# A change to a kernel

A Trainium2 kernel in Tile. Each change is traced through the code before it is run; then its result is given, and at the end why.

## The inputs

From the reference program:

~~~python
kernel_name = 'mk_xattn_seq_d1_seqx_r4_64a91f'
~~~

The reference program's inputs, by name, type and shape:

~~~text
x: float32 [16, 112, 320]
ctx_2048: float32 [16, 375, 512]
fside_S_0: float32 [112]
L0_xattn_W_q: float32 [320, 320]
L0_xattn_W_k: float32 [512, 320]
L0_xattn_W_v: float32 [512, 320]
L0_xattn_W_k_ip: float32 [512, 320]
L0_xattn_W_v_ip: float32 [512, 320]
L0_xattn_W_out: float32 [320, 320]
L0_xattn_b_out: float32 [320]
~~~

## The kernel

This version passes the check below.

~~~python
from contextlib import ExitStack
import concourse.bass as bass
import concourse.tile as tile
from concourse import mybir
from concourse.masks import make_identity
from concourse._compat import with_exitstack
F32 = mybir.dt.float32
F32R = mybir.dt.float32r
BF16 = mybir.dt.bfloat16
F16 = mybir.dt.float16
AF = mybir.ActivationFunctionType
ALU = mybir.AluOpType
AX = mybir.AxisListType
PSUM = bass.MemoryType.PSUM
S, C, E, H, DH = 112, 320, 512, 20, 16
TT, NI = 371, 4
TP = TT + 1
XW = NI + TP
EK = E // 128
HT = ((0, 0, 128, 0, 0, 8), (1, 0, 128, 64, 0, 8), (2, 0, 32, 0, 8, 2), (2, 32, 32, 64, 8, 2))
CK = ((0, 128), (1, 128), (2, 64))
T0 = (0, 116, 244)
TN = (116, 128, 127)
TE = (116, 244, 372)
US = 264
UO = DH + NI
UW = 2 * US + UO + TE[2]
MC = 4
LEAD = 10
STEP = 860.0
KR = 64
XO = C + KR
PW = 372
EPS = 1e-12
@with_exitstack
def xattn_kernel(ctx: ExitStack, tc: tile.TileContext, x, xT, cT, ipT, ipN, fs,
                 wq, wk, wvk, wki, wvi, wo, bo, msk, one, out):
    nc = tc.nc
    NB = x.shape[0]
    NH = NB * H
    NTOK = ipN.shape[0]
    pe, act, dve, pool, sp = nc.tensor, nc.scalar, nc.vector, nc.gpsimd, nc.sync
    cp = ctx.enter_context(tc.tile_pool(name="cp", bufs=1))
    p1 = ctx.enter_context(tc.tile_pool(name="p1", bufs=1))
    p2 = ctx.enter_context(tc.tile_pool(name="p2", bufs=2))
    p3 = ctx.enter_context(tc.tile_pool(name="p3", bufs=3))
    dram = ctx.enter_context(tc.tile_pool(name="dram", bufs=1, space=bass.MemoryType.DRAM))
    psS = ctx.enter_context(tc.tile_pool(name="psS", bufs=2, space=PSUM))
    psT = ctx.enter_context(tc.tile_pool(name="psT", bufs=2, space=PSUM))
    psZ = ctx.enter_context(tc.tile_pool(name="psZ", bufs=2, space=PSUM))
    psM = psT
    psA = ctx.enter_context(tc.tile_pool(name="psA", bufs=2, space=PSUM))
    todo = {}
    now = [0]
    def at(delay, eng, fn):
        todo.setdefault((now[0] + delay, eng), []).append(fn)
    def run(eng):
        for fn in todo.pop((now[0], eng), []):
            fn()
    moves = []
    def restack(n=3):
        for _ in range(min(n, len(moves))):
            moves.pop(0)()
    def run_all():
        while todo:
            for eng in "avp":
                run(eng)
            restack(99)
            now[0] += 1
    class Chain:
        LAG = {"vv": 0, "va": 1, "vm": 2, "vp": 2, "av": 1, "am": 2, "aa": 0, "ma": 0, "mv": 0, "mm": 0,
               "pv": 2, "pp": 1, "pm": 1, "ap": 1, "mp": 1, "pa": 1}
        def __init__(self):
            self.ops, self.ready, self.last = [], 0, None
        def add(self, *ops):
            if not self.ops:
                self.last = None
            self.ops.extend(ops)
        def take(self, eng):
            if not self.ops or self.ops[0][0] != eng:
                return None
            if self.last and now[0] < self.last[1] + self.LAG[self.last[0] + eng]:
                return None
            op = self.ops.pop(0)
            op[1]()
            self.last = (eng, now[0])
            return op[2] if len(op) > 2 else 0
        def drain(self):
            while self.ops:
                self.ops.pop(0)[1]()
    mq, gq, dq = Chain(), Chain(), Chain()
    def trickle(n=1):
        for _ in range(n):
            for q in (mq, gq, dq):
                if q.take("v") is not None:
                    break
    def pA():
        return psA.tile([128, 512], F32, tag="A", name="pa")
    def pM():
        return psM.tile([128, 512], F32, tag="T", name="pm")
    def pcopy(dst, src):
        pool.tensor_scalar(dst, src, 1.0, 1.0, ALU.mult, ALU.mult)
    def slot(u):
        return u[:, 0:3 * US].rearrange("p (k w) -> p k w", w=US)[:, :, 0:DH]
    ident = cp.tile([128, 128], F32, name="ident")
    make_identity(nc, ident)
    identh = cp.tile([128, 128], F16, name="identh")
    dve.tensor_copy(identh, ident)
    half = cp.tile([128, H], F32, name="half")
    dve.memset(half, 0.5)
    KS = [cp.tile([128, H // 2, XW], F16, name=f"KS{i}") for i in range(2)]
    QS = [cp.tile([128, H // 2 * S + 16], F16, name=f"QS{i}") for i in range(2)]
    QV = [t[:, 0:H // 2 * S].rearrange("p (h s) -> p h s", s=S) for t in QS]
    PL = [cp.tile([128, 3, 128], BF16, name=f"PL{i}") for i in range(4)]
    U = [[cp.tile([128, 2, UW], F32R, name=f"U{i}{j}") for j in range(2)] for i in range(2)]
    XX = [[cp.tile([128, EK, XO + XW], F32R, name=f"XX{i}{j}") for j in range(2)] for i in range(2)]
    PN = cp.tile([128, (LEAD + 2) * PW], F32, name="PN")
    Ub = [[cp.tile([128, UW], BF16, name=f"Ub{i}{j}") for j in range(2)] for i in range(2)]
    def ones(j):
        for p in (48, 112):
            sp.dma_start(KS[j][p:p + 3], one.rearrange("p (h t) -> p h t", t=XW))
    def fill_constants():
        for t in QS:
            dve.memset(t[:, H // 2 * S:], 0.0)
        for t in PL:
            dve.memset(t[:, :, S:128], 0.0)
        for i in range(2):
            dve.memset(U[i][0][:, :, UO + TE[0]:US].bitcast(F32), 0.0)
            dve.memset(Ub[i][0][:, UO + TE[0]:US], 0.0)
    def load(w, o, q=sp, k0=0, k1=9):
        rows, n = w.shape
        parts = []
        for k in range(k0, min(k1, -(-rows // 128)), 2):
            m = min(2, rows // 128 - k)
            raw = PN[:, o:o + 2 * n].rearrange("p (k c) -> p k c", c=n)
            o += 2 * n
            if m > 0:
                q.dma_start(raw[:, 0:m], w[128 * k:128 * (k + m)].rearrange("(k p) c -> p k c", p=128))
                parts.append((raw[:, 0:m], k, k + m, 128))
            else:
                r = rows - 128 * k
                q.dma_start(raw[0:r, 0], w[128 * k:rows])
                parts.append((raw[0:r, 0:1], k, k + 1, r))
        return parts
    def parts_of(parts, hi, lo, engs):
        for j, (raw, k0, k1, p) in enumerate(parts):
            e = engs[j]
            act.copy(hi[0:p, k0:k1], raw)
            e.tensor_tensor(lo[0:p, k0:k1], raw, hi[0:p, k0:k1].bitcast(F32), ALU.subtract)
    WQh, WQl = (cp.tile([128, 3, C], F32R, name=f"wq{j}") for j in range(2))
    WKh, WKl = (cp.tile([128, EK, 256], F32R, name=f"wk{j}") for j in range(2))
    WOh, WOl = (cp.tile([128, 3, C], F32R, name=f"wo{j}") for j in range(2))
    fst = cp.tile([S, 1], F32, name="fst")
    bob = cp.tile([S, C], F32, name="bob")
    mskt = cp.tile([80, C], F32, name="mskt")
    iph = cp.tile([128, EK, NTOK], F32R, name="iph")
    ipl = cp.tile([128, EK, NTOK], F32R, name="ipl")
    kip = cp.tile([128, 2, 2, NTOK], F16, name="kip")
    kipr = cp.tile([128, NTOK], F16, name="kipr")
    vipd = dram.tile([NTOK, C], F32, name="vipd")
    def image_keys(ipTt, parts):
        for mt in range(3):
            ps = pA()
            n = 0
            for raw, k0, k1, _ in parts:
                for k in range(k0, k1):
                    pe.matmul(ps[:, 0:NTOK], raw[:, k - k0, 128 * mt:128 * mt + 128], ipTt[:, k], start=n == 0, stop=n == EK - 1)
                    n += 1
            if mt < 2:
                act.copy(kip[:, mt, 0], ps[:, 0:NTOK])
                dve.tensor_tensor(kip[:, mt, 1], ps[:, 0:NTOK], kip[:, mt, 0], ALU.subtract)
            else:
                act.copy(kipr, ps[:, 0:NTOK])
                dve.tensor_tensor(kipr[KR:128], ps[KR:128, 0:NTOK], kipr[KR:128], ALU.subtract)
    def image_norm(ipNt):
        ss = cp.tile([NTOK, 1], F32, name="ss")
        ipj = p2.tile([NTOK, E], F32, tag="V", name="ipj")
        dve.scalar_tensor_tensor(out=ipj, in0=ipNt, scalar=1.0, in1=ipNt, op0=ALU.mult, op1=ALU.mult, accum_out=ss)
        pool.tensor_tensor(ss, ss, half[0:NTOK, 0:1], ALU.pow)
        dve.tensor_scalar(ss, ss, EPS, None, ALU.max)
        dve.reciprocal(ss, ss)
        dve.tensor_scalar(ipj, ipNt, ss, None, ALU.mult)
        pt = pA()
        for k in range(EK):
            pe.transpose(pt[:, k * NTOK:(k + 1) * NTOK], ipj[:, k * 128:(k + 1) * 128], ident[0:NTOK, 0:NTOK])
        ptv = pt[:, 0:EK * NTOK].rearrange("p (k t) -> p k t", k=EK)
        act.copy(iph, ptv)
        dve.tensor_tensor(ipl, ptv, iph.bitcast(F32), ALU.subtract)
    def image_values(ipTt, parts):
        ps = pA()
        n = 0
        for raw, k0, k1, _ in parts:
            for k in range(k0, k1):
                pe.matmul(ps[0:NTOK, 0:C], ipTt[:, k], raw[:, k - k0], start=n == 0, stop=n == EK - 1)
                n += 1
        vip = p1.tile([NTOK, C], F32, tag="vbd", name="vip")
        act.copy(vip, ps[0:NTOK, 0:C])
        sp.dma_start(out=vipd, in_=vip)
    V, QP, RAW, XR, XS = {}, {}, {}, {}, {}
    NM, LS, IPS, ZT, QQ, RL, N2 = {}, {}, {}, {}, {}, {}, {}
    PF, PH, SP_, ZP, TPs = {}, {}, {}, {}, {}
    ready = set()
    seen = {"T": -1, "Z": -1, "K": -1, "R": -1, "U": -1, "M": -1}
    def fetch_ctx(b):
        for k in range(EK):
            raw = p1.tile([128, TP], F32, tag="craw", name="craw", bufs=4)
            sp.dma_start(raw, cT[b, 128 * k:128 * k + 128])
            RAW[b, k] = raw
    def fetch_x(g):
        w = min(2, NB - 2 * g) * S
        raw = p1.tile([128, 3, 2 * S], F32, tag="xr", name="xr")
        sp.dma_start(raw[:, 0:2, 0:w], xT[0:256, 2 * g * S:2 * g * S + w].rearrange("(k p) t -> p k t", p=128))
        sp.dma_start(raw[0:64, 2, 0:w], xT[256:320, 2 * g * S:2 * g * S + w])
        XR[g] = raw
    def qsplit(g):
        w = min(2, NB - 2 * g) * S
        raw = XR.pop(g)
        xh = p1.tile([128, 3, 2 * S], F32R, tag="xh", name="xh")
        xl = p1.tile([128, 3, 2 * S], F32R, tag="xl", name="xl")
        XS[g] = xh, xl
        for k0, k1, p in ((0, 2, 128), (2, 3, 64)):
            at(0, "a", lambda k0=k0, k1=k1, p=p: act.copy(xh[0:p, k0:k1, 0:w], raw[0:p, k0:k1, 0:w]))
            at(0, "v", lambda k0=k0, k1=k1, p=p: dve.tensor_tensor(
                xl[0:p, k0:k1, 0:w], raw[0:p, k0:k1, 0:w], xh[0:p, k0:k1, 0:w].bitcast(F32), ALU.subtract))
        at(0, "p", lambda: ready.add(("x", g)))
    open_ = [0]
    def close():
        open_[0] -= 1
    def qproj(g):
        w = min(2, NB - 2 * g) * S
        while ("x", g) not in ready:
            yield -1
        xh, xl = XS.pop(g)
        QP[g] = qp = p1.tile([128, 3, 2, 2 * S], F16, tag="qp", name="qp")
        for mt, m in CK:
            while open_[0] > 1:
                yield -1
            open_[0] += 1
            ps = pA()
            n = 0
            for k, p in CK:
                for a, b in ((WQh, xh), (WQl, xh), (WQh, xl)):
                    pe.matmul(ps[0:m, 0:w], a[0:p, k, 128 * mt:128 * mt + m], b[0:p, k, 0:w], start=n == 0, stop=n == 8)
                    n += 1
                    yield 105
            def evac(mt=mt, m=m, ps=ps):
                q1, q2 = (qp[0:m, mt, j, 0:w] for j in range(2))
                at(0, "a", lambda: act.activation(q1, ps[0:m, 0:w], AF.Copy, scale=0.25))
                at(0, "v", lambda: dve.scalar_tensor_tensor(out=q2, in0=ps[0:m, 0:w], scalar=0.25, in1=q1,
                                                            op0=ALU.mult, op1=ALU.subtract))
                at(0, "v", close)
            evac()
    def qstack(b):
        qp, c0 = QP[b // 2], (b % 2) * S
        assert seen["T"] >= H * (b - 1) - 1
        for mt, p0, n, r0, h0, nh in HT:
            for r, c in enumerate((0, 0, 1)):
                moves.append(lambda mt=mt, p0=p0, n=n, r=r0 + 16 * r, c=c, h0=h0, nh=nh: sp.dma_start(
                    out=QV[b % 2][r:r + 16, h0:h0 + nh], in_=qp[p0:p0 + n, mt, c, c0:c0 + S]))
    def split(b, k):
        Xh, Xl = (t[:, :, XO:XO + XW] for t in XX[b % 2])
        raw = RAW.pop((b, k))
        e, n = ((pool, "p") if k % 2 else (dve, "v"))
        at(0, "a", lambda: act.copy(Xh[:, k, NI:XW], raw))
        at(0, n, lambda: e.tensor_tensor(Xl[:, k, NI:XW], raw, Xh[:, k, NI:XW].bitcast(F32), ALU.subtract))
        if k == 0:
            at(0, "a", lambda: act.copy(Xh[:, :, 0:NI], iph[:, :, NI * b:NI * b + NI]))
            at(0, "v", lambda: dve.tensor_copy(Xl[:, :, 0:NI], ipl[:, :, NI * b:NI * b + NI].bitcast(F32)))
        at(0, "p", lambda: ready.add((b, k)))
        if k == EK - 1 and b + 1 < NB:
            at(2, "p", lambda: fetch_ctx(b + 1))
    def kvg(b):
        while seen["T"] < H * (b - 1) - 1:
            yield -1
        XXh, XXl = XX[b % 2]
        Xh, Xl = (t[:, :, XO:XO + XW] for t in XX[b % 2])
        if b > 0:
            qstack(b)
        def stack(kps, mt, done):
            assert seen["T"] >= H * (b - 1) - 1
            for mt_, p0, n, r0, h0, nh in HT:
                if mt_ != mt:
                    continue
                for r, c in ((0, 0), (2, 0), (1, 1)):
                    moves.append(lambda p0=p0, n=n, r=r0 + 16 * r, c=c, h0=h0, nh=nh: sp.dma_start(
                        out=KS[b % 2][r:r + 16, h0:h0 + nh, :], in_=kps[c][p0:p0 + n]))
            if done:
                moves.append(lambda: seen.update({done: b}))
        for mt in range(2):
            while open_[0] > 1:
                yield -1
            open_[0] += 1
            ps = pA()
            n = 0
            for k in range(EK):
                while (b, k) not in ready:
                    yield -1
                for a, x_ in ((WKh, Xh), (WKl, Xh), (WKh, Xl)):
                    pe.matmul(ps[:, 0:TP], a[:, k, 128 * mt:128 * mt + 128], x_[:, k, NI:XW], start=n == 0, stop=n == 11)
                    n += 1
                    yield 158
            def evac(mt=mt, ps=ps):
                kp = p2.tile([128, 2, XW], F16, tag="kp", name="kp")
                k1, k2 = (kp[:, j, NI:XW] for j in range(2))
                at(0, "a", lambda: act.copy(k1, ps[:, 0:TP]))
                at(0, "v", lambda: dve.tensor_tensor(k2, ps[:, 0:TP], k1, ALU.subtract))
                at(0, "v", close)
                at(0, "v", lambda: dve.tensor_copy(kp[:, :, 0:NI], kip[:, mt, :, NI * b:NI * b + NI]))
                at(0, "p", lambda: stack([kp[:, j] for j in range(2)], mt, "K" if mt else None))
            evac()
        yield 0
        while seen["Z"] < H * (b - 1) - 1:
            yield -1
        V[b] = Vt = p2.tile([128, 3, C], F32, tag="V", name="V")
        krt = p1.tile([128, 3, 2 * KR], F16, tag="krt", name="krt")
        u, ub = U[b % 2][0], Ub[b % 2][0]
        if b + 1 < NB:
            split(b + 1, 0)
        for t in range(3):
            if t == 1 and b % 2 and b + 1 < NB:
                qsplit((b + 1) // 2)
            if t == 2 and b % 2 and b + 1 < NB:
                yield from qproj((b + 1) // 2)
                if b + 3 < NB:
                    at(2, "p", lambda: fetch_x((b + 3) // 2))
            c0, w = NI + T0[t], NI + TE[t]
            for o, e in ((0, XO + w),) if t == 0 else ((XO, XO + w), (0, XO)):
                while open_[0] > 1:
                    yield -1
                open_[0] += 1
                ps = pA()
                n = 0
                for k in range(EK):
                    for a, x_ in ((Xh, XXh), (Xh, XXl), (Xl, XXh)):
                        pe.matmul(ps[:, 0:e - o], a[:, k, c0:c0 + 128], x_[:, k, o:e], start=n == 0, stop=n == 11)
                        n += 1
                        yield max((e - o) / 2.4, 107)
                def values(ps=ps):
                    kr = krt[:, t, 0:KR]
                    at(0, "a", lambda t=t: act.copy(Vt[:, t], ps[:, 0:C]))
                    at(0, "a", lambda: act.copy(kr, ps[:, C:XO]))
                    at(0, "v", lambda t=t: dve.tensor_tensor(krt[:, t, KR:2 * KR], ps[:, C:XO], kr, ALU.subtract))
                def gram(t=t, c0=c0, w=w, ps=ps[:, XO - o:e - o]):
                    s0 = US * t + DH
                    hi, lo = u[:, 0, s0:s0 + w], u[:, 1, s0:s0 + w]
                    for (d0, d1, sc) in ((0, c0, 1.0), (c0, w, 0.5)):
                        at(0, "a", lambda d0=d0, d1=d1, sc=sc: act.activation(hi[:, d0:d1], ps[:, d0:d1], AF.Copy, scale=sc))
                        at(0, "v", lambda d0=d0, d1=d1, sc=sc: dve.scalar_tensor_tensor(
                            out=lo[:, d0:d1], in0=ps[:, d0:d1], scalar=sc, in1=hi[:, d0:d1].bitcast(F32),
                            op0=ALU.mult, op1=ALU.subtract))
                    at(1, "p", lambda: pcopy(ub[:, s0:s0 + w], hi.bitcast(F32)))
                if o == 0:
                    values()
                if e > XO:
                    gram()
                at(0, "v", close)
            if b + 1 < NB:
                split(b + 1, t + 1)
        def last():
            slots_hi(H * b)
            slots_lo(H * b)
            pool.dma_start(out=U[b % 2][1], in_=u)
            sp.dma_start(out=Ub[b % 2][1], in_=ub)
            seen["U"] = b
        at(1, "p", last)
        at(0, "v", lambda: ready.add(("kr", b)))
        while ("kr", b) not in ready or open_[0] > 1:
            yield -1
        open_[0] += 1
        ps = psA.tile([128, 1024], F16, tag="A", name="pa")
        for t in range(3):
            pe.transpose(ps[:, T0[t]:TE[t]], krt[0:TE[t] - T0[t], t], identh[0:TE[t] - T0[t], 0:TE[t] - T0[t]])
            yield 55
        krp = p2.tile([128, 2, XW], F16, tag="kp", name="kp")[:, 0]
        at(0, "a", lambda: act.copy(krp[:, NI:XW], ps[:, 0:TP]))
        at(0, "v", close)
        at(0, "v", lambda: dve.tensor_copy(krp[:, 0:NI], kipr[:, NI * b:NI * b + NI]))
        at(0, "p", lambda: stack([krp[0:KR], krp[KR:128]], 2, "R"))
        yield 0
    def scores_mm(i):
        b, h = divmod(i, H)
        SP_[i] = ps = psS.tile([128, 512], F32, tag="S", name="pss")
        r0, h2 = 64 * (h % 2), h // 2
        pe.matmul(ps[:, 0:NI + TT], QS[b % 2][r0:r0 + 48, h2 * S:h2 * S + 128], KS[b % 2][r0:r0 + 48, h2, 0:NI + TT],
                  start=True, stop=True)
    def scores_max(i):
        b, h = divmod(i, H)
        if h == 0:
            NM[b] = p3.tile([S, H], F32, tag="nm", name="nm")
            LS[b] = p3.tile([S, H], F32, tag="ls", name="ls")
        dve.tensor_reduce(NM[b][:, h:h + 1], SP_[i][0:S, NI:NI + TT], AX.X, ALU.max, negate=True)
        if h % MC == MC - 1:
            max_rows(i)
    def scores_ip(i):
        b, h = divmod(i, H)
        if h == 0:
            IPS[b] = p3.tile([S, H, NI], F32, tag="ips", name="ips")
        act.copy(IPS[b][:, h], SP_[i][0:S, 0:NI])
    def pn(i):
        o = i % (LEAD + 2) * PW
        return PN[0:S, o:o + TT]
    def scores_exp(i):
        b, h = divmod(i, H)
        act.activation(pn(i), SP_.pop(i)[0:S, NI:NI + TT], AF.Exp, bias=NM[b][:, h:h + 1],
                       accum_out=LS[b][:, h:h + 1])
    def max_rows(i):
        b, h = divmod(i, H)
        h0 = h - MC + 1
        nmv = NM[b][:, h0:h0 + MC].rearrange("p (i t) -> p t i", t=2)
        m3 = p2.tile([S, 2, 3, MC // 2], F16, tag="m3", name="m3")
        r = p2.tile([S, 2, MC // 2], F32, tag="mr", name="mr")
        mT = p2.tile([3 * MC, S], F16, tag="mT", name="mT")
        box = []
        def tr():
            box.append(psM.tile([128, 1024], F16, tag="T", name="pm"))
            pe.transpose(box[0][0:3 * MC, 0:S], m3.rearrange("p t j i -> p (t j i)"), identh[0:S, 0:S])
        def ev():
            act.copy(mT, box[0][0:3 * MC, 0:S])
            for t in range(2):
                sp.dma_start(out=QV[b % 2][64 * t + 48:64 * t + 51, h0 // 2:(h0 + MC) // 2],
                             in_=mT[3 * MC // 2 * t:3 * MC // 2 * (t + 1)])
            seen["M"] = i
        mq.add(("v", lambda: dve.tensor_copy(m3[:, :, 0], nmv)),
               ("v", lambda: dve.tensor_tensor(r, nmv, m3[:, :, 0], ALU.subtract)),
               ("v", lambda: dve.tensor_copy(m3[:, :, 1], r)),
               ("v", lambda: dve.tensor_tensor(m3[:, :, 2], r, m3[:, :, 1], ALU.subtract)),
               ("m", tr, 100), ("a", ev))
    def probs_mm(i):
        b, h = divmod(i, H)
        assert seen["M"] >= i
        seen["T"] = i
        r0, h2 = 64 * (h % 2), h // 2
        TPs[i] = pt = psT.tile([128, 512], F32, tag="T", name="pt")
        for k in range(3):
            pe.matmul(pt[:, k * S:(k + 1) * S], KS[b % 2][r0:r0 + 51, h2, NI + T0[k]:NI + T0[k] + 128],
                      QV[b % 2][r0:r0 + 51, h2], start=True, stop=True)
    def probs_exp(i):
        PF[i] = pf = p2.tile([128, 3, S], F32, tag="pf", name="pf", bufs=3)
        act.activation(pf, TPs.pop(i)[:, 0:3 * S].rearrange("p (k s) -> p k s", k=3), AF.Exp)
    def probs_hi(i):
        ph = p2.tile([128, 3, S], F32R, tag="ph", name="ph", bufs=4)
        dve.tensor_copy(ph, PF[i])
        PH[i] = (ph, PL[i % 4])
    def probs_lo(i):
        ph, pl = PH[i]
        pool.tensor_tensor(pl[:, :, 0:S], PF.pop(i), ph.bitcast(F32), ALU.subtract)
    def slots_hi(i):
        b, h = divmod(i, H)
        u, ub = U[b % 2][i % 2], Ub[b % 2][i % 2]
        vs = V[b][:, :, DH * h:DH * h + DH]
        act.copy(slot(u[:, 0]), vs)
        act.copy(slot(ub), vs)
    def slots_lo(i):
        b, h = divmod(i, H)
        u = U[b % 2][i % 2]
        vs = V[b][:, :, DH * h:DH * h + DH]
        pool.tensor_tensor(slot(u[:, 1]), vs, slot(u[:, 0]).bitcast(F32), ALU.subtract)
    PLAN = (("l", 2), ("h0", 2), ("h0", 0), ("l", 1), ("h1", 2), ("h0", 1), ("h1", 1), ("h1", 0), ("l", 0))
    def mix_mm(i):
        b, h = divmod(i, H)
        ph, pl = PH.pop(i)
        seen["Z"] = i
        u, ub = U[b % 2][i % 2], Ub[b % 2][i % 2]
        ZP[i] = z = psZ.tile([128, 512], F32, tag="Z", name="pz")
        for n, (kind, k) in enumerate(PLAN):
            w, kk, c0 = UO + TE[k], TN[k], US * k
            st, sto = n == 0, n == len(PLAN) - 1
            if kind == "l":
                pe.matmul(z[:, 0:w], pl[0:kk, k], ub[0:kk, c0:c0 + w], start=st, stop=sto)
            else:
                pe.matmul(z[0:S, 0:w], ph[0:kk, k], u[0:kk, int(kind[1]), c0:c0 + w], start=st, stop=sto)
    def mix_out(i):
        b, h = divmod(i, H)
        if h == 0:
            QQ[b] = p2.tile([S, H], F32, tag="qq", name="qq")
        z = ZP.pop(i)
        jk = p1.tile([S, TT], BF16, tag="jk", name="jk")
        dve.scalar_tensor_tensor(out=jk, in0=z[0:S, UO:UO + TT], scalar=1.0, in1=pn(i),
                                 op0=ALU.mult, op1=ALU.mult, accum_out=QQ[b][:, h:h + 1])
        if h % 5 == 4:
            norm(b, h - 4)
    def mix_text(i):
        b, h = divmod(i, H)
        if h == 0:
            ZT[b] = p2.tile([S, H, UO], F32, tag="zt", name="zt")
        dve.tensor_copy(ZT[b][:, h], ZP[i][0:S, 0:UO])
    def norm(b, h0):
        if h0 == 0:
            RL[b] = p2.tile([S, H], F32, tag="rl", name="rl")
            N2[b] = p2.tile([S, H], F32, tag="n2", name="n2")
        hs = slice(h0, h0 + 5)
        rl, n2, ls, qq = RL[b][:, hs], N2[b][:, hs], LS[b][:, hs], QQ[b][:, hs]
        gq.add(("v", lambda: dve.reciprocal(rl, ls)),
               ("v", lambda: dve.scalar_tensor_tensor(out=n2, in0=qq, scalar=2.0, in1=rl, op0=ALU.mult, op1=ALU.mult)),
               ("v", lambda: dve.tensor_tensor(n2, n2, rl, ALU.mult)),
               ("v", lambda: dve.tensor_scalar(n2, n2, 0.0, None, ALU.max)),
               ("p", lambda: pool.tensor_tensor(n2, n2, half[0:S, 0:5], ALU.pow)))
    def finish(b):
        zt, ips, rl, n2 = ZT.pop(b), IPS.pop(b), RL.pop(b), N2.pop(b)
        fu = p2.tile([S, H, NI], F32, tag="fu", name="fu")
        m4 = p2.tile([S, H], F32, tag="m4", name="m4")
        xt = p1.tile([S, C], F32, tag="xt", name="xt")
        at_ = p1.tile([S, H, DH], F32, tag="at", name="at")
        atf = at_.rearrange("p h d -> p (h d)")
        vbd = p1.tile([80, C], F32, tag="vbd", name="vbd")
        pipT = p1.tile([80, S], F32, tag="pipT", name="pipT")
        ah = p1.tile([128, 3, S], F32R, tag="ah", name="ah")
        al = p1.tile([128, 3, S], F32R, tag="al", name="al")
        ps = {}
        def bc(t, n):
            return t.unsqueeze(2).to_broadcast((S, H, n))
        sp.dma_start(vbd, vipd[NI * b:NI * b + NI].unsqueeze(0).to_broadcast((H, NI, C)))
        sp.dma_start(xt, x[b])
        def start():
            dve.tensor_tensor(at_, zt[:, :, 0:DH], bc(rl, DH), ALU.mult)
        def tr1():
            ps["t"] = pM()
            pe.transpose(ps["t"][0:80, 0:S], fu.rearrange("p h n -> p (h n)"), ident[0:S, 0:S])
        def imm():
            ps["i"] = pM()
            pe.matmul(ps["i"][0:S, 0:C], pipT, vbd, start=True, stop=True)
        def tr2():
            ps["a"] = pM()
            for k, p in CK:
                pe.transpose(ps["a"][0:p, k * S:(k + 1) * S], atf[:, 128 * k:128 * k + p], ident[0:S, 0:S])
        def src(k0, k1, p):
            return ps["a"][0:p, k0 * S:k1 * S].rearrange("p (k s) -> p k s", s=S)
        def ahi():
            act.copy(ah[:, 0:2], src(0, 2, 128))
            act.copy(ah[0:64, 2:3], src(2, 3, 64))
        def alo(k0, k1, p):
            dve.tensor_tensor(al[0:p, k0:k1], src(k0, k1, p), ah[0:p, k0:k1].bitcast(F32), ALU.subtract)
        def omm():
            ps["o"] = pM()
            n = 0
            for a, w in ((ah, WOh), (ah, WOl), (al, WOh)):
                for k, p in CK:
                    pe.matmul(ps["o"][0:S, 0:C], a[0:p, k], w[0:p, k], start=n == 0, stop=n == 8)
                    n += 1
        def end():
            dve.tensor_tensor(xt, ps["o"][0:S, 0:C], xt, ALU.add)
            sp.dma_start(out[b], xt)
        tt, ts = dve.tensor_tensor, dve.tensor_scalar
        dq.add(
            ("v", start),
            ("p", lambda: pool.tensor_tensor(vbd, vbd, mskt, ALU.mult)),
            ("v", lambda: ts(n2, n2, EPS, None, ALU.max)),
            ("v", lambda: dve.reciprocal(n2, n2)),
            ("v", lambda: dve.scalar_tensor_tensor(out=n2, in0=n2, scalar=0.5, in1=rl, op0=ALU.mult, op1=ALU.mult)),
            ("v", lambda: tt(fu, zt[:, :, DH:UO], bc(n2, NI), ALU.mult)),
            ("v", lambda: tt(fu, fu, ips, ALU.add)),
            ("v", lambda: dve.tensor_reduce(m4, fu, AX.X, ALU.max)),
            ("v", lambda: tt(fu, fu, bc(m4, NI), ALU.subtract)),
            ("a", lambda: act.activation(fu, fu, AF.Exp)),
            ("v", lambda: dve.tensor_reduce(m4, fu, AX.X, ALU.add)),
            ("v", lambda: dve.reciprocal(m4, m4)),
            ("v", lambda: ts(m4, m4, fst, None, ALU.mult)),
            ("v", lambda: tt(fu, fu, bc(m4, NI), ALU.mult)),
            ("p", lambda: pool.tensor_tensor(xt, xt, bob, ALU.add)),
            ("m", tr1, 110),
            ("a", lambda: act.copy(pipT, ps["t"][0:80, 0:S])),
            ("m", imm, 540),
            ("v", lambda: tt(atf, ps["i"][0:S, 0:C], atf, ALU.add)),
            ("m", tr2, 340),
            ("a", ahi),
            ("v", lambda: alo(0, 2, 128)),
            ("v", lambda: alo(2, 3, 64)),
            ("m", omm, 1200),
            ("v", end),
        )
    warm = Ub[1][1][:, 0:512]
    dve.memset(warm, 0.0)
    pw = psZ.tile([128, 512], F32, tag="Z", name="pw")
    for _ in range(12):
        pe.matmul(pw, warm[:, 0:128], warm, start=True, stop=True)
    fetch_x(0)
    rq = load(wq, 0)
    ipTt = p1.tile([128, EK, NTOK], F32, tag="ah", name="ipTt")
    pool.dma_start(ipTt, ipT.rearrange("(k p) t -> p k t", p=128))
    rki = load(wki, 960, pool)
    fetch_ctx(0)
    rk = load(wk, 2496)
    ipNt = p2.tile([NTOK, E], F32, tag="V", name="ipNt")
    pool.dma_start(ipNt, ipN)
    fill_constants()
    qsplit(0)
    run_all()
    parts_of(rq, WQh, WQl, (dve, dve))
    for _ in qproj(0):
        run_all()
    qstack(0)
    ones(0)
    if NB > 2:
        fetch_x(1)
    image_keys(ipTt, rki)
    rv = load(wvk, 3520, k1=2) + load(wvk, 0, k0=2)
    parts_of(rk, WKh, WKl, (dve, pool))
    image_norm(ipNt)
    for k in range(EK):
        split(0, k)
    run_all()
    g0 = kvg(0)
    for _ in range(25):
        next(g0)
        run_all()
    parts_of(rv, XX[0][0][:, :, 0:XO], XX[0][1][:, :, 0:XO], (dve, pool))
    for t, src_ in ((fst, fs), (bob, bo.to_broadcast((S, C))), (mskt, msk)):
        pool.dma_start(t, src_)
    rvi = load(wvi, 960)
    ro = load(wo, 2496)
    for _ in g0:
        run_all()
    run_all()
    for j in range(2):
        pool.dma_start(out=XX[1][j][:, :, 0:XO], in_=XX[0][j][:, :, 0:XO])
    ones(1)
    image_values(ipTt, rvi)
    parts_of(ro, WOh, WOl, (pool, pool))
    def prep_all():
        for b in range(1, NB):
            yield from kvg(b)
    a_gen = prep_all()
    for j in range(min(LEAD, NH)):
        scores_mm(j)
        scores_max(j)
        scores_ip(j)
        scores_exp(j)
        if j >= MC:
            mq.drain()
    for j in range(2):
        probs_mm(j)
        probs_exp(j)
        probs_hi(j)
        probs_lo(j)
    def force(what, b):
        if seen[what] < b:
            while seen[what] < b:
                if next(a_gen, -1) < 0:
                    for key in sorted(todo, key=lambda k: (k[0], "avp".index(k[1]))):
                        for fn in todo.pop(key):
                            fn()
                    restack(99)
    credit = 0.0
    base = now[0]
    for i in range(NH + LEAD):
        now[0] = base + i
        if i >= NH and not dq.ops:
            break
        b, h = divmod(i, H)
        if i < NH:
            if h == 0:
                force("U", b)
            credit += STEP
            while credit > 0:
                c = next(a_gen, -1)
                if c < 0:
                    credit = min(credit, 0.0)
                    break
                credit -= c
            c = dq.take("m")
            if c is not None:
                credit -= c
            mix_mm(i)
            if i + 2 < NH:
                probs_mm(i + 2)
            if i + LEAD < NH:
                force("R" if (i + LEAD) % H >= 16 else "K", (i + LEAD) // H)
                scores_mm(i + LEAD)
            mq.take("m")
        else:
            dq.take("m")
        mq.take("a")
        if h + 1 < H and i < NH:
            slots_hi(i + 1)
        if 0 < i and i + LEAD - 1 < NH:
            scores_ip(i + LEAD - 1)
            scores_exp(i + LEAD - 1)
        run("a")
        if i + 2 < NH:
            probs_exp(i + 2)
        dq.take("a")
        trickle()
        if i < NH:
            mix_text(i)
            mix_out(i)
        trickle()
        if i + 2 < NH:
            probs_hi(i + 2)
        trickle()
        if i + LEAD < NH:
            scores_max(i + LEAD)
        trickle()
        run("v")
        trickle()
        if h + 1 < H and i < NH:
            slots_lo(i + 1)
        if i + 2 < NH:
            probs_lo(i + 2)
        run("p")
        restack()
        gq.take("p") is None and dq.take("p")
        if i < NH and h == H - 1:
            assert not dq.ops, len(dq.ops)
            gq.drain()
            finish(b)
    dq.drain()
def _layout(inputs):
    import numpy as np
    x = np.asarray(inputs["x"])
    ctx_ = np.asarray(inputs["ctx_2048"])
    NB = x.shape[0]
    g = lambda n: np.asarray(inputs["L0_xattn_" + n])
    text = ctx_[:, 0:TT]
    ip = ctx_[:, TT:].reshape(NB * NI, E)
    cT = np.concatenate([text, text[:, 0:TP - TT]], axis=1).transpose(0, 2, 1)
    perm = []
    for hs in (range(0, 16, 2), range(1, 16, 2), (16, 18), (17, 19)):
        perm += [h * DH + d for d in range(DH) for h in hs]
    perm = np.array(perm)
    msk = np.zeros((80, C), np.float32)
    for h in range(H):
        msk[NI * h:NI * h + NI, DH * h:DH * h + DH] = 1.0
    arrays = {
        "x": x, "xT": x.reshape(NB * S, C).T, "cT": cT, "ipT": ip.T, "ipN": ip,
        "fs": np.asarray(inputs["fside_S_0"]).reshape(S, 1),
        "wq": g("W_q")[:, perm], "wk": g("W_k")[:, perm[0:256]],
        "wvk": np.concatenate([g("W_v"), g("W_k")[:, perm[256:]]], axis=1),
        "wki": g("W_k_ip")[:, np.concatenate([perm, perm[256:]])], "wvi": g("W_v_ip"), "wo": g("W_out"),
        "bo": g("b_out").reshape(1, C), "msk": msk,
        "one": np.ones((3, H // 2 * XW), np.float16),
    }
    return {k: np.ascontiguousarray(v) for k, v in arrays.items()}
def kernel(**inputs):
    import concourse.bacc as _bacc
    from concourse.bass_utils import run_bass_kernel_spmd as _run
    nc = _bacc.Bacc("TRN2", target_bir_lowering=False, num_devices=1)
    arrays = _layout(inputs)
    args = [nc.dram_tensor(f"in_{n}", a.shape, mybir.dt.from_np(a.dtype), kind="ExternalInput").ap()
            for n, a in arrays.items()]
    out = nc.dram_tensor("out_0", arrays["x"].shape, F32, kind="ExternalOutput").ap()
    with tile.TileContext(nc, schedule_with_timeline_sim=True) as tc:
        xattn_kernel(tc, *args, out)
    r = _run(nc, [{f"in_{n}": a for n, a in arrays.items()}], core_ids=[0])
    return r.results[0]["out_0"]
~~~

## The check

Each version is built for the chip and then run in the instruction-level simulator with its race detector on. The run must end, and the outputs must be finite and agree with the reference within bounds. A version can fail by a data race, a semaphore race, a deadlock, NaN or inf, wrong values, a read of memory that it has not written, or a refusal by the build. The simulator fills memory that was never written with NaN and refuses most reads of bytes that still belong to an earlier tile. Tile gives a tile its slot at its first write; tiles of one tag take their slots in the order in which the code first writes them, while other ready work may be reordered; a deadlock over slots is found when the kernel is built.

## Change 1, to the kernel above

~~~diff
--- before.py
+++ after.py
@@ -94,8 +94,11 @@
             for q in (mq, gq, dq):
                 if q.take("v") is not None:
                     break
+    boot = [4]
     def pA():
-        return psA.tile([128, 512], F32, tag="A", name="pa")
+        boot[0] += 1 if boot[0] else 0
+        p, t = ((psA, "A"), (psZ, "Z"), (psS, "S"), (psT, "T"))[boot[0] % 4]
+        return p.tile([128, 512], F32, tag=t, name="pa")
     def pM():
         return psM.tile([128, 512], F32, tag="T", name="pm")
     def pcopy(dst, src):
@@ -263,12 +266,15 @@
         e, n = ((pool, "p") if k % 2 else (dve, "v"))
         at(0, "a", lambda: act.copy(Xh[:, k, NI:XW], raw))
         at(0, n, lambda: e.tensor_tensor(Xl[:, k, NI:XW], raw, Xh[:, k, NI:XW].bitcast(F32), ALU.subtract))
-        if k == 0:
-            at(0, "a", lambda: act.copy(Xh[:, :, 0:NI], iph[:, :, NI * b:NI * b + NI]))
-            at(0, "v", lambda: dve.tensor_copy(Xl[:, :, 0:NI], ipl[:, :, NI * b:NI * b + NI].bitcast(F32)))
+        if k == 0 and b > 0:
+            image_columns(b)
         at(0, "p", lambda: ready.add((b, k)))
         if k == EK - 1 and b + 1 < NB:
             at(2, "p", lambda: fetch_ctx(b + 1))
+    def image_columns(b):
+        Xh, Xl = (t[:, :, XO:XO + XW] for t in XX[b % 2])
+        at(0, "a", lambda: act.copy(Xh[:, :, 0:NI], iph[:, :, NI * b:NI * b + NI]))
+        at(0, "v", lambda: dve.tensor_copy(Xl[:, :, 0:NI], ipl[:, :, NI * b:NI * b + NI].bitcast(F32)))
     def kvg(b):
         while seen["T"] < H * (b - 1) - 1:
             yield -1
@@ -568,49 +574,66 @@
             ("m", omm, 1200),
             ("v", end),
         )
+    def scores(j):
+        scores_mm(j)
+        scores_max(j)
+        scores_ip(j)
+        scores_exp(j)
+        mq.drain()
     warm = Ub[1][1][:, 0:512]
     dve.memset(warm, 0.0)
     pw = psZ.tile([128, 512], F32, tag="Z", name="pw")
-    for _ in range(12):
+    for _ in range(9):
         pe.matmul(pw, warm[:, 0:128], warm, start=True, stop=True)
     fetch_x(0)
     rq = load(wq, 0)
+    rk = load(wk, 2496, pool)
+    fetch_ctx(0)
     ipTt = p1.tile([128, EK, NTOK], F32, tag="ah", name="ipTt")
     pool.dma_start(ipTt, ipT.rearrange("(k p) t -> p k t", p=128))
     rki = load(wki, 960, pool)
-    fetch_ctx(0)
-    rk = load(wk, 2496)
     ipNt = p2.tile([NTOK, E], F32, tag="V", name="ipNt")
     pool.dma_start(ipNt, ipN)
+    rv = load(wvk, 3520, k1=2) + load(wvk, 0, k0=2)
     fill_constants()
+    ones(0)
     qsplit(0)
     run_all()
     parts_of(rq, WQh, WQl, (dve, dve))
     for _ in qproj(0):
         run_all()
     qstack(0)
-    ones(0)
-    if NB > 2:
-        fetch_x(1)
-    image_keys(ipTt, rki)
-    rv = load(wvk, 3520, k1=2) + load(wvk, 0, k0=2)
-    parts_of(rk, WKh, WKl, (dve, pool))
-    image_norm(ipNt)
+    restack(99)
+    parts_of(rk, WKh, WKl, (dve, dve))
     for k in range(EK):
         split(0, k)
     run_all()
     g0 = kvg(0)
     for _ in range(25):
         next(g0)
-        run_all()
+    image_keys(ipTt, rki)
+    run_all()
+    if NB > 2:
+        fetch_x(1)
+    image_norm(ipNt)
+    image_columns(0)
+    run_all()
     parts_of(rv, XX[0][0][:, :, 0:XO], XX[0][1][:, :, 0:XO], (dve, pool))
     for t, src_ in ((fst, fs), (bob, bo.to_broadcast((S, C))), (mskt, msk)):
         pool.dma_start(t, src_)
     rvi = load(wvi, 960)
     ro = load(wo, 2496)
-    for _ in g0:
+    boot[0] = 0
+    j = 0
+    for n, _ in enumerate(g0):
         run_all()
+        if n >= 12 and n % 5 == 2 and j < min(LEAD, NH):
+            scores(j)
+            j += 1
     run_all()
+    while j < min(LEAD, NH):
+        scores(j)
+        j += 1
     for j in range(2):
         pool.dma_start(out=XX[1][j][:, :, 0:XO], in_=XX[0][j][:, :, 0:XO])
     ones(1)
@@ -620,13 +643,6 @@
         for b in range(1, NB):
             yield from kvg(b)
     a_gen = prep_all()
-    for j in range(min(LEAD, NH)):
-        scores_mm(j)
-        scores_max(j)
-        scores_ip(j)
-        scores_exp(j)
-        if j >= MC:
-            mq.drain()
     for j in range(2):
         probs_mm(j)
         probs_exp(j)
~~~

### Trace

1. The diff, hunk by hunk.
   - `boot`/`pA()`: until `boot[0] = 0`, `pA` tiles rotate over tags A, Z, S, T in four PSUM pools.
   - `split`/`image_columns`: the copy of image columns 0..3 into `XX` leaves `split` for b = 0 and becomes a function called later.
   - `scores(j)`: four score calls plus `mq.drain()`.
   - Prologue: 9 warm matmuls instead of 12. `rk` and `fetch_ctx(0)` move up, and `rk` goes to the pool queue. The `rv` load and `ones(0)` move before `qsplit(0)`. `image_keys` and `image_norm` move after 25 steps of `g0`. Scores are interleaved into the rest of `g0`.
   - The old scores loop, which stood after `prep_all`, is removed.

2. PSUM rotation. `boot[0] += 1 if boot[0] else 0` gives 5, 6, 7, 8 and so on, so tags Z, S, T, A in turn. Each tile is [128, 512] F32, 2048 bytes per partition, one bank, and the four pools hold 2 banks each, the chip's 8. Do later tiles of S, T, Z wait for ever? The boot tiles are evacuated by `evac`, by `image_keys` or by `image_norm` before `boot[0] = 0`, so they release. With 0 the index is 0 and the tag is A, as in the steady loop. No cycle appears.

3. The 25 steps without `run_all()`. For b = 0, `kvg` passes `seen["T"] < -21` at once. mt = 0 yields 12 times with `open_` at 1, then queues `evac`. At mt = 1 the test `open_[0] > 1` is false, `open_` becomes 2, and 12 more yields follow. The 25th step is `yield 0`. No `-1` is needed in between, because `(0, k)` became ready in the `run_all()` after `split(0, k)`.
   The queued `evac` reads `kip`. `image_keys` writes `kip` in the code before the next `run_all()`, so the copy has its producer. The K matmuls read only `x_[:, k, NI:XW]`, so the late `image_columns(0)` is not needed by them. It follows `image_norm`, which writes `iph` and `ipl`, and precedes the V and gram matmuls.

4. The moved `rv` load, and who owns the bytes of `PN`. `load` places raw weights in column ranges of the one tile `PN`:
   - `rq = load(wq, 0)`: n = 320, so k 0..1 take columns 0..639, and the 64-row rest takes 640..959.
   - `rki = load(wki, 960)`: n = 320 + 64 = 384, so columns 960..2495.
   - `rk = load(wk, 2496)`: n = 256, so columns 2496..3519.
   - `load(wvk, 3520, k1=2)`: n = 384, so columns 3520..4287.
   - `load(wvk, 0, k0=2)`: one trip, k = 2, columns 0..767.

   `PN` has 12 * 372 = 4464 columns, so all of this is in bounds. The last range lies on top of `rq`.

5. Is `rq` consumed before that load? The old order was `parts_of(rq, WQh, WQl, (dve, dve))`, then `qproj(0)`, then the `rv` load. The new order puts `rv = load(wvk, 3520, k1=2) + load(wvk, 0, k0=2)` before `fill_constants()`, and `parts_of(rq, ...)` comes only after `qsplit(0)` and `run_all()`. Tile takes dependencies from code order: the second DMA into columns 0..767 is a write after the first, and `parts_of(rq)` is a read after that second write. So `act.copy(hi[0:p, k0:k1], raw)` for `rq` receives `wvk` rows 256..511 viewed with stride 320. All of k = 0 and k = 1 and columns 640..767 of the 64-row rest are foreign. `WQh` and `WQl` hold the wrong matrix. This holds on every schedule, because the ordering itself delivers the wrong bytes.

6. Does it show as a race or an unwritten read instead? Every byte read was written by a DMA, and Tile orders the accesses. `PN` is allocated once in `cp` with one slot, so no earlier tile's bytes are involved. The result is finite weights of the wrong identity. `qproj(0)` then forms wrong queries for samples 0 and 1, and `WQh` also serves every later pair.

7. Interleaved scores and `PN`. `scores_exp(j)` writes `PN[0:S, j*372 : j*372+371]`, for j = 0..9 columns 0..3718. `rvi = load(wvi, 960)` holds columns 960..2239. `ro = load(wo, 2496)` holds 2496..3135 and the rest at 3136..3455. The readers `image_values(ipTt, rvi)` and `parts_of(ro, WOh, WOl, (pool, pool))` lie between the hunks, unchanged, after `ones(1)`. The removed scores loop stood after them; the new calls stand before. Thus j = 2 (744..1114) through j = 6 (2232..2602) overwrite `rvi` on partitions 0..111, and j = 6..9 overwrite `ro`. Image values and the output projection are then computed from exponentials, a second certain corruption.

8. Other inputs of early `scores(j)`. Heads 0..9 need only the mt 0 and 1 stacks, written by the `run_all()` after `image_keys`. `qstack(0)` is followed by `restack(99)`. Rows `r0:r0+48` of `QS` and `KS` are all filled. `mq.drain()` on an empty chain does nothing at j = 0; at j = 3 and 7 it runs the transpose and sets `seen["M"]`, so `probs_mm(0)` and `probs_mm(1)` pass their assertion.

9. Could NaN arise first? `scores_exp` subtracts the row maximum taken from the same scores, so the exponents are at most 0 and the sum is at least about 1. The `m3` split is F16 and overflows only for maxima beyond 65504, which projections by a weight matrix in place of `W_q` give no reason to expect. The corrupted output weights are exponentials between 0 and 1. `n2` is clamped before its power. Values stay finite.

10. Weighing. No build refusal, cycle or unordered access was found. The earliest and certain fault is the `wvk` load over `rq` before its split; the scores written over `rvi` and `ro` come second and are also certain. Both give ordered, finite, wrong data, so the forecast is a mismatch against the reference.

Verdict before the run: it gives wrong values (chance of passing: 3 in 100).

### Result

The version read memory that it had not written, or went out of bounds.

~~~text
RuntimeError: Attempt to read data for sbuf tensor qp_181 (id: 52) accessed memory that's uninitialized
~~~

## Trying a fix

The message names `qp_181`, the tile that `qproj(0)` fills. Its last `evac()` queues the mt = 2 copies through `at`, and the generator ends without another yield, so `for _ in qproj(0): run_all()` leaves them in `todo`. The change's `restack(99)` then issues the moves of `qstack(0)`, whose `HT` entries with mt = 2 read slice 2 of `qp` before any write in code order. The queued work has to be emitted first; `run_all()` does that and then restacks. The tile `PN` holds two further faults, named in steps 5 and 7: `load(wvk, 0, k0=2)` overwrites `rq` before its split, and early scores overwrite `rvi` and `ro`. That load must follow `parts_of(rq, ...)`, and both consumers must precede the scores.

~~~diff
--- before.py
+++ after.py
@@ -595,5 +595,5 @@
     ipNt = p2.tile([NTOK, E], F32, tag="V", name="ipNt")
     pool.dma_start(ipNt, ipN)
-    rv = load(wvk, 3520, k1=2) + load(wvk, 0, k0=2)
+    rv = load(wvk, 3520, k1=2)
     fill_constants()
     ones(0)
@@ -601,8 +601,9 @@
     run_all()
     parts_of(rq, WQh, WQl, (dve, dve))
+    rv += load(wvk, 0, k0=2)
     for _ in qproj(0):
         run_all()
     qstack(0)
-    restack(99)
+    run_all()
     parts_of(rk, WKh, WKl, (dve, dve))
     for k in range(EK):
@@ -624,4 +625,6 @@
     rvi = load(wvi, 960)
     ro = load(wo, 2496)
+    image_values(ipTt, rvi)
+    parts_of(ro, WOh, WOl, (pool, pool))
     boot[0] = 0
     j = 0
@@ -638,6 +641,4 @@
         pool.dma_start(out=XX[1][j][:, :, 0:XO], in_=XX[0][j][:, :, 0:XO])
     ones(1)
-    image_values(ipTt, rvi)
-    parts_of(ro, WOh, WOl, (pool, pool))
     def prep_all():
         for b in range(1, NB):
~~~

`run_all()` emits the mt = 2 copies and then the nine query moves per parity pair in order, so `qp` is written before it is read. Columns 0..767 of `PN` are reloaded only after the `rq` split, and `rvi` and `ro` are consumed before exponentials cover them. `image_values` takes one more rotating PSUM tile, of tag S, evacuated at once, with `open_` at 0. No tile grows. A slot cycle in the interleaved prologue remains the main risk. Chance of passing: 88 in 100.

The patched version passed the check.

The pass confirms the patched version as a whole, not run on a chip; no run tested the `PN` hunks alone. The patch cures the fault. The forecast's "nine query moves per parity pair" is false: `HT` gives twelve moves, six per parity. Given up are the early load of `wvk` rows 256 to 511 and the place of `image_values` and the `wo` split after the scores. A `run_all()` before `qstack(0)` would also do.

## Why change 1 failed

A read needs a write earlier in the code, or Tile has no producer to order before it; the code and the checker's message give this rule. In the first kernel `qstack(0)` only filled `moves`, and the next `run_all()` ran "a" and "v" before its own `restack(99)`. A chip would be harmed: stale SBUF bytes would become queries of heads 16 to 19 of sample 0.

The trace in hindsight. Step 8 went wrong. It cites "`qstack(0)` is followed by `restack(99)`" as support for "Rows `r0:r0+48` of `QS` and `KS` are all filled", and limits itself to heads 0 to 9. The writers of those heads were sound; the moves of heads 16 to 19, issued by the same call, were never matched to a writer. Step 3 had counted the identical habit in `kvg`, an `evac` left queued after the last matmul yield, but `qproj`'s last trip was not followed. Its text, `yield 105` inside the loop and `evac()` after it, showed the fault.

Step 6 checked unwritten reads for `PN` only. Step 9's "Values stay finite" overlooks the unwritten chunk of `qp`, which the simulator fills with NaN and refuses to read. Step 10's forecast of a mismatch is false, because the run stops at that read, although the `wvk` load it calls earliest does stand earlier in the code. Steps 5 and 7 hold by the code, but no run showed their outcome. The patched version has neither fault: `rv += load(wvk, 0, k0=2)` follows `parts_of(rq, ...)`, and `image_values(ipTt, rvi)` and `parts_of(ro, ...)` precede the first `scores(j)`.

To carry over. When a change issues deferred moves directly, in place of a flush that first runs queued evacuations, run the producing generator to its last statement and check that work queued after its final yield is emitted before the moves.
